# A change to a kernel

A Trainium2 kernel in Tile for eight cores. Each change is traced through the code before it is run; then its result is given, and at the end why.

## The inputs

From the reference program:

~~~python
kernel_name = 'mk_decoder_postln_d1_seqx_r4_689a29'
~~~

The reference program's inputs, by name, type and shape, before any split over the cores:

~~~text
x: bfloat16 [8, 256, 512]
fside_S2_0: bfloat16 [256]
ctx_2048: bfloat16 [8, 256, 512]
L0_attn_q1_w: bfloat16 [512, 512]
L0_attn_k1_w: bfloat16 [512, 512]
L0_attn_q2_w: bfloat16 [512, 512]
L0_attn_k2_w: bfloat16 [512, 512]
L0_attn_v_w: bfloat16 [512, 512]
L0_attn_o_w: bfloat16 [512, 512]
L0_attn_lambda_param: bfloat16 [16]
L0_xattn_k: bfloat16 [32, 512]
L0_ffn_w1: bfloat16 [1365, 512]
L0_ffn_w3: bfloat16 [1365, 512]
L0_ffn_w2: bfloat16 [512, 1365]
~~~

## The kernel

This version passes the check below.

~~~python
import math
import concourse.bass as bass
import concourse.tile as tile
from concourse import mybir
from concourse.libnrt import PhysicalAddress, get_dma_mask_from_physical, logical_to_physical_core_id
BF = mybir.dt.bfloat16
F32 = mybir.dt.float32
U16 = mybir.dt.uint16
ACT = mybir.ActivationFunctionType
ALU = mybir.AluOpType
AX = mybir.AxisListType
P = 128
GROUPS = [list(range(8))]
HID = 1365
CH = 126
NCH = 11
HS = 6 * CH
HP = NCH * CH
REST = HID - HS - 4 * CH
W1O, W3O = 0, HS
FF = 2 * HS + 16
MAGIC = 192.0
def input_shard_spec():
    ax = ("core_a", "core_b", "hbm")
    return {
        "x": (ax, None, None),
        "ctx_2048": (ax, None, None),
        "L0_ffn_w1": (None, ("core_a", "core_b")),
        "L0_ffn_w3": (None, ("core_a", "core_b")),
        "L0_ffn_w2": (ax, None),
    }
def kernel(tc, ins, outs):
    nc = tc.nc
    out = outs[0]
    x_d, ctx_d = ins["x"], ins["ctx_2048"]
    skip_d, lam_d, kc_d = ins["fside_S2_0"], ins["L0_attn_lambda_param"], ins["L0_xattn_k"]
    w1_d, w3_d, w2_d = ins["L0_ffn_w1"], ins["L0_ffn_w3"], ins["L0_ffn_w2"]
    WN = ["q1", "k1", "q2", "k2", "v", "o"]
    w_d = {n: ins["L0_attn_%s_w" % n] for n in WN}
    scale = 1.0 / math.sqrt(32.0)
    def rev(ap):
        st = [list(q) for q in ap.ap]
        return bass.AP(ap.tensor, ap.offset + (st[-1][1] - 1) * st[-1][0], st[:-1] + [[-st[-1][0], st[-1][1]]])
    import contextlib
    with contextlib.ExitStack() as es:
        cp = es.enter_context(tc.sbuf_pool(name="const", bufs=1))
        wk = es.enter_context(tc.sbuf_pool(name="work", bufs=2))
        b8 = es.enter_context(tc.sbuf_pool(name="big8", bufs=3))
        psM = es.enter_context(tc.psum_pool(name="psM", bufs=8))
        dp = es.enter_context(tc.tile_pool(name="dram", bufs=1, space=bass.MemoryType.DRAM))
        wz = cp.tile([P, 512], BF, name="wz")
        nc.vector.memset(wz[:], 0.0)
        ident = cp.tile([P, P], BF, name="ident")
        nc.gpsimd.affine_select(out=ident[:], in_=wz[:, 0:P], compare_op=ALU.not_equal, fill=1.0, base=0,
                                pattern=[[-1, P]], channel_multiplier=1)
        warm = psM.tile([P, 512], F32, name="psm")
        for i in range(6):
            nc.tensor.matmul(warm[:], lhsT=wz[:, 0:P], rhs=wz[:], start=True, stop=True)
        x_sb = cp.tile([P, 2, 512], BF, name="x_sb")
        nc.sync.dma_start(out=x_sb[:], in_=x_d[0].rearrange("(t p) d -> p t d", p=P))
        wn = {}
        for g in range(3):
            t = b8.tile([P, 2, 4, 512], BF, name="wn%d" % g, tag="big8")
            for j in range(2):
                wn[WN[2 * g + j]] = t[:, j]
        for lo, hi in ((0, 1), (1, 4)):
            for n in WN[:5]:
                nc.sync.dma_start(out=wn[n][:, lo:hi],
                                  in_=w_d[n][lo * P:hi * P, :].rearrange("(c p) d -> p c d", p=P))
        pid = nc.sync.partition_id()
        w13s = []
        half = pid % 2
        for w, nm in ((w1_d, "w1s"), (w3_d, "w3s")):
            t = cp.tile([CH, 6, P], BF, name=nm)
            nc.gpsimd.memset(t[96:CH, 4, :], 0.0)
            nc.gpsimd.memset(t[:, 5, :], 0.0)
            nc.sync.dma_start(
                out=t[:, 0:4, :], in_=w[bass.ds(half * HS, 4 * CH), :].rearrange("(c p) d -> p c d", p=CH)
            )
            nc.sync.dma_start(out=t[0:REST, 4, :], in_=w[bass.ds(half * HS + 4 * CH, REST), :])
            nc.sync.dma_start(out=t[REST:CH, 4, :], in_=w[4 * CH + REST:5 * CH, :], cond=half < 1)
            nc.sync.dma_start(out=t[:, 5, :], in_=w[5 * CH:HS, :], cond=half < 1)
            w13s.append(t)
        w1s, w3s = w13s
        w2s = cp.tile([64, HP], BF, name="w2s")
        nc.vector.memset(w2s[:, HID:HP], 0.0)
        nc.sync.dma_start(out=w2s[:, 0:HID], in_=w2_d[:, :])
        nc.sync.dma_start(out=wn["o"], in_=w_d["o"].rearrange("(c p) d -> p c d", p=P))
        ctx_sb = cp.tile([P, 2, 512], BF, name="ctx_sb")
        nc.sync.dma_start(out=ctx_sb[:], in_=ctx_d[0].rearrange("(t p) d -> p t d", p=P))
        skip_sb = cp.tile([P, 2], BF, name="skip_sb")
        with nc.allow_non_contiguous_dma(reason="256 values"):
            nc.sync.dma_start(out=skip_sb[:], in_=skip_d.rearrange("(t p) -> p t", p=P))
        lam_sb = cp.tile([P, 16], BF, name="lam_sb")
        nc.sync.dma_start(out=lam_sb[:], in_=bass.AP(lam_d, 0, [[0, P], [1, 16]]))
        ksb = cp.tile([32, 512], BF, name="ksb")
        nc.sync.dma_start(out=ksb[:], in_=kc_d[:, :])
        krev = cp.tile([32, 640], BF, name="krev")
        nc.gpsimd.memset(krev[:, 512:640], 0.0)
        nc.gpsimd.tensor_copy(out=krev[:, 0:512], in_=rev(ksb[:]))
        kpad = dp.tile([32, 640], BF, name="kpad")
        nc.sync.dma_start(out=kpad[:], in_=krev[:])
        G = cp.tile([P, 32, 512], BF, name="G")
        x1rep = cp.tile([P, 16, 512], BF, name="x1rep")
        def load_g(g):
            kp = kpad[:]
            nc.sync.dma_start(
                out=G[:, 8 * g:8 * g + 8, :],
                in_=bass.AP(kp.tensor, kp.offset + 8 * g * 640, [[1, P], [640, 8], [1, 512]]),
            )
        load_g(0)
        load_g(1)
        def load_rest():
            for h2 in range(2):
                for j in range(8):
                    nc.sync.dma_start(
                        out=x1rep[64 * h2 + 8 * j:64 * h2 + 8 * j + 8, :, :],
                        in_=bass.AP(ctx_d, 8 * h2 * 512, [[512, 8], [16 * 512, 16], [1, 512]]),
                    )
            load_g(2)
            load_g(3)
        ones = cp.tile([P, P], BF, name="ones")
        nc.vector.memset(ones[:], 1.0)
        onesf = cp.tile([P, P], F32, name="onesf")
        nc.vector.memset(onesf[:], 1.0)
        Bs = cp.tile([P, 16], BF, name="Bs")
        nc.gpsimd.affine_select(out=Bs[:], in_=ones[:, 0:16], compare_op=ALU.is_ge, fill=0.0, base=0,
                                pattern=[[-8, 16]], channel_multiplier=1)
        nc.gpsimd.affine_select(out=Bs[:], in_=Bs[:], compare_op=ALU.is_ge, fill=0.0, base=7,
                                pattern=[[8, 16]], channel_multiplier=-1)
        Sel = cp.tile([P, 2, 32], BF, name="Sel")
        nc.vector.memset(Sel[:], 0.0)
        for pp in range(2):
            nc.vector.tensor_copy(out=Sel[:, pp, 16 * pp:16 * pp + 16], in_=Bs[:])
        BD = cp.tile([P, 16, 8], BF, name="BD")
        nc.vector.tensor_copy(out=BD[:], in_=Bs[:].unsqueeze(2).to_broadcast([P, 16, 8]))
        mhalf = cp.tile([P, 1], F32, name="mhalf")
        nc.vector.memset(mhalf[:], -0.5)
        mmag = cp.tile([P, 1], F32, name="mmag")
        nc.vector.memset(mmag[:], -MAGIC)
        pmag = cp.tile([P, 1], F32, name="pmag")
        nc.vector.memset(pmag[:], MAGIC)
        pick = cp.tile([P, 2, P], BF, name="pick")
        gate = cp.tile([P, 1], F32, name="gate")
        pk = cp.tile([P, 2], F32, name="pk")
        nc.vector.tensor_reduce(out=pk[:], in_=ident[:].rearrange("p (i z) -> p z i", z=32)[:, 0:2, :], axis=AX.X,
                                op=ALU.add)
        nc.vector.tensor_copy(out=pick[:], in_=pk[:].unsqueeze(2).to_broadcast([P, 2, P]))
        negm = []
        for i in range(4):
            t = cp.tile([P, P], BF, name="negm%d" % i)
            nc.vector.memset(t[:], 0.0)
            negm.append(t)
        def tr(o, i):
            k = i.shape[0]
            nc.tensor.transpose(o, i, ident[:k, :k])
        xT = cp.tile([P, 4, 256], BF, name="xT")
        ps = psM.tile([P, 4, 256], BF, name="psm")
        for t in range(2):
            for c in range(4):
                tr(ps[:, c, t * P:(t + 1) * P], x_sb[:, t, c * P:(c + 1) * P])
        nc.vector.tensor_copy(out=xT[:], in_=ps[:])
        qk = {n: cp.tile([P, 4, 256], BF, name="p_" + n) for n in WN[:4]}
        va = cp.tile([P, 2, 16, 33], BF, name="va")
        nc.vector.memset(va[:, :, :, 32:33], 1.0)
        def proj_transpose(names, ec):
            k = len(names)
            w = wk.tile([P, 2, 4, P], BF, name="wTc", bufs=4)
            if ec == 0:
                for j, n in enumerate(names):
                    ps = psM.tile([P, 4, P], BF, name="psm")
                    for dc in range(4):
                        tr(ps[:, dc, :], wn[n][:, ec, dc * P:(dc + 1) * P])
                    if j:
                        nc.vector.tensor_copy(out=w[:, j], in_=ps[:])
                    else:
                        nc.scalar.copy(out=w[:, j], in_=ps[:])
                return w
            ps = psM.tile([P, 2, 4, P], BF, name="psm")
            for j, n in enumerate(names):
                for dc in range(4):
                    tr(ps[:, j, dc, :], wn[n][:, ec, dc * P:(dc + 1) * P])
            if ec < 2 and names[0] != "q2":
                nc.scalar.copy(out=w[:, 0:k], in_=ps[:, 0:k])
            else:
                nc.vector.tensor_copy(out=w[:, 0:k], in_=ps[:, 0:k])
            return w
        def proj_apply(names, ec, w):
            if names == ("v",):
                pp = psM.tile([P, 256], F32, name="psm")
                for t in range(2):
                    for dc in range(4):
                        nc.tensor.matmul(pp[:, t * P:(t + 1) * P], lhsT=xT[:, dc, t * P:(t + 1) * P],
                                         rhs=w[:, 0, dc, :], start=(dc == 0), stop=(dc == 3))
                nc.scalar.copy(out=va[:, :, 4 * ec:4 * ec + 4, 0:32],
                               in_=pp[:].rearrange("p (t h e) -> p t h e", t=2, h=4))
            else:
                if ec:
                    both = psM.tile([P, 2, 256], F32, name="psm")
                    pps = [both[:, j] for j in range(2)]
                else:
                    pps = [psM.tile([P, 256], F32, name="psm")[:] for j in range(2)]
                for j in range(2):
                    for dc in range(4):
                        nc.tensor.matmul(pps[j], lhsT=w[:, j, dc, :], rhs=xT[:, dc, :], start=(dc == 0), stop=(dc == 3))
                for j, n in enumerate(names):
                    if j and ec == 0:
                        nc.vector.tensor_copy(out=qk[n][:, ec, :], in_=pps[j])
                    else:
                        nc.scalar.copy(out=qk[n][:, ec, :], in_=pps[j])
        NAMES = {"a": ("q1", "k1"), "b": ("q2", "k2"), "v": ("v",)}
        held = {}
        def projections(seq):
            for op in seq.split():
                kind, m, ec = op[0], op[1], int(op[2])
                if kind == "T":
                    held[m, ec] = proj_transpose(NAMES[m], ec)
                else:
                    proj_apply(NAMES[m], ec, held.pop((m, ec)))
                yield
        wTo = cp.tile([P, 4, 512], BF, name="wTo")
        def transpose_o():
            for half in range(2):
                ps = psM.tile([P, 2, 512], BF, name="psm")
                for dd in range(2):
                    dc = half * 2 + dd
                    for ec in range(4):
                        tr(ps[:, dd, ec * P:(ec + 1) * P], wn["o"][:, ec, dc * P:(dc + 1) * P])
                nc.vector.tensor_copy(out=wTo[:, 2 * half:2 * half + 2, :], in_=ps[:])
                yield
        sums = cp.tile([P, 4], F32, name="sums")
        sc = cp.tile([P, 4], F32, name="sc")
        s23 = cp.tile([P, 1], F32, name="s23")
        own = cp.tile([P, FF], BF, name="own")
        own2 = cp.tile([P, NCH * 64], BF, name="own2")
        nc.gpsimd.memset(sums[:], 0.0)
        nc.gpsimd.memset(own2[96:P, :], 0.0)
        nc.gpsimd.memset(own[:, 2 * HS:FF], 0.0)
        fw = cp.tile([P, 8, FF], BF, name="fw")
        fw2 = cp.tile([P, 8, NCH * 64], BF, name="fw2")
        def ffn_weights():
            shards = ((w1s, CH, 6 * P), (w3s, CH, 6 * P), (w2s, 64, HP))
            def flat(i):
                return shards[i][0][:].rearrange("p c d -> p (c d)") if i < 2 else shards[i][0][:]
            def magnitudes(i):
                n, f = shards[i][1:]
                junk = wk.tile([P, NCH * P], BF, name="junk", tag="gT")
                nc.vector.tensor_scalar(out=junk[:n, :f].bitcast(U16), in0=flat(i).bitcast(U16), scalar1=0x7FFF,
                                        scalar2=None, op0=ALU.bitwise_and)
                return junk
            def add_up(i, junk):
                n, f = shards[i][1:]
                m = P if i < 2 else CH
                for c in range(f // m):
                    nc.tensor.matmul(pss[0:m, i:i + 1], lhsT=junk[:n, c * m:c * m + m], rhs=ones[:n, 0:1],
                                     start=(c == 0), stop=(c == f // m - 1))
            def transposed(i):
                t, n, m = ((w1s, 6, CH), (w3s, 6, CH), (w2s, NCH, 64))[i]
                ps = psM.tile([P, n, m], BF, name="psm")
                for c in range(n):
                    if i < 2:
                        tr(ps[:, c, :], t[:, c, :])
                    else:
                        tr(ps[0:CH, c, :], t[:, CH * c:CH * c + CH])
                return ps
            def collect(i, ps):
                n, o = ((P, own[:, 0:HS]), (P, own[:, HS:2 * HS]), (CH, own2[0:CH, :]))[i]
                nc.scalar.activation(out=o, in_=ps[0:n].rearrange("p a b -> p (a b)"), func=ACT.Identity,
                                     bias=mmag[0:n, :])
            def ternary(i):
                n = shards[i][1]
                v = flat(i)
                nc.vector.tensor_scalar(out=v, in0=v, scalar1=rsc[:n, i:i + 1], scalar2=MAGIC, op0=ALU.mult, op1=ALU.add)
                nc.vector.tensor_scalar(out=v, in0=v, scalar1=MAGIC - 1, scalar2=MAGIC + 1, op0=ALU.max, op1=ALU.min)
            s_own = cp.tile([1, 4], F32, name="s_own")
            s_all = cp.tile([1, 8, 4], F32, name="s_all")
            with tc.collective(replica_groups=GROUPS, shared_outs=[s_all[:]], sems=1, stream="s") as cc:
                j0 = magnitudes(0)
                yield
                pss = psM.tile([P, 4], F32, name="psm")
                add_up(0, j0)
                j1 = magnitudes(1)
                yield
                add_up(1, j1)
                j2 = magnitudes(2)
                yield
                add_up(2, j2)
                yield
                nc.vector.tensor_copy(out=sums[:, 0:2], in_=pss[:, 0:2])
                nc.vector.tensor_copy(out=sums[0:CH, 2:3], in_=pss[0:CH, 2:3])
                yield
                nc.tensor.matmul(pss[0:1, :], lhsT=onesf[:, 0:1], rhs=sums[:], start=True, stop=True)
                yield
                nc.vector.tensor_copy(out=s_own[:], in_=pss[0:1, :])
                inc = cc.remote_dma_broadcast_einops(s_all[:], s_own[:], remote_sem=cc.sems[0], repeat="R p f -> S p R f")
                cc.wait_inc(cc.sems[0], inc, acquire=[s_all[:]])
                nc.gpsimd.memset(G[:, 16:32:8, 0:1], 0.0)
                nc.gpsimd.memset(x1rep[:, 0, 0:1], 0.0)
                load_rest()
            yield
            with tc.collective(replica_groups=GROUPS, shared_outs=[fw[:], fw2[:]], sems=2, stream="w") as cc:
                s_red = cp.tile([1, 4], F32, name="s_red")
                nc.vector.tensor_reduce(out=s_red[:], in_=s_all[:].rearrange("p r f -> p f r"), axis=AX.X, op=ALU.add)
                yield
                psr = psM.tile([P, 4], F32, name="psm")
                nc.tensor.matmul(psr[:], lhsT=onesf[0:1, :], rhs=s_red[:], start=True, stop=True)
                yield
                nc.vector.tensor_scalar(out=sc[:], in0=psr[:], scalar1=1.0 / (HID * 512), scalar2=None, op0=ALU.mult)
                rsc = cp.tile([P, 4], F32, name="rsc")
                nc.vector.reciprocal(out=rsc[:, 0:3], in_=sc[:, 0:3])
                nc.vector.tensor_tensor(out=s23[:], in0=sc[:, 1:2], in1=sc[:, 2:3], op=ALU.mult)
                yield
                ternary(0)
                yield
                ternary(1)
                yield
                collect(0, transposed(0))
                yield
                collect(1, transposed(1))
                inc = cc.remote_dma_broadcast_einops(fw[:], own[:], remote_sem=cc.sems[0], repeat="R p f -> S p R f")
                cc.wait_inc(cc.sems[0], inc, acquire=[fw[:]])
                yield
                ternary(2)
                yield
                ps = transposed(2)
                yield
                collect(2, ps)
                inc = cc.remote_dma_broadcast_einops(fw2[:], own2[:], remote_sem=cc.sems[1], repeat="R p f -> S p R f")
                cc.wait_inc(cc.sems[1], inc, acquire=[fw2[:]])
            yield
        x2e = cp.tile([P, 2, 4, P, 8], BF, name="x2e")
        ctxs = cp.tile([P, 2, 512], BF, name="ctxs")
        cT = cp.tile([P, 2, 4, P], BF, name="cT")
        skf = cp.tile([P, 2], F32, name="skf")
        def ctx_layouts():
            ps = psM.tile([P, 2, 4, P], BF, name="psm")
            for t in range(2):
                for c in range(4):
                    tr(ps[:, t, c, :], ctx_sb[:, t, c * P:(c + 1) * P])
            nc.scalar.copy(out=cT[:], in_=ps[:])
            nc.vector.tensor_copy(out=skf[:], in_=skip_sb[:])
            for t in range(2):
                nc.vector.tensor_scalar(out=ctxs[:, t], in0=ctx_sb[:, t], scalar1=skf[:, t:t + 1], scalar2=None,
                                        op0=ALU.mult)
            for t in range(2):
                for c in range(4):
                    nc.gpsimd.tensor_copy(out=x2e[:, t, c], in_=cT[:, t, c].unsqueeze(2).to_broadcast([P, P, 8]))
                    yield
        class Norm:
            def __init__(self, *ys, act=False):
                self.ys, self.act = ys, act
                k = len(ys)
                self.st = wk.tile([P, k, 6], F32, name="st%d" % k)
                for i in range(k):
                    self.stats(i)
            def stats(self, i):
                nc.vector.bn_stats(out=self.st[:, i], in_=self.ys[i])
                if i < len(self.ys) - 1:
                    return
                self.mv = wk.tile([P, 2], F32, name="mv")
                nc.vector.bn_aggr(out=self.mv[:], in_=self.st[:].rearrange("p k s -> p (k s)"))
                ve = wk.tile([P, 1], F32, name="ve")
                nc.vector.tensor_scalar(out=ve[:], in0=self.mv[:, 1:2], scalar1=1e-5, scalar2=None, op0=ALU.add)
                self.rs = wk.tile([P, 1], F32, name="rs")
                nc.gpsimd.tensor_tensor(out=self.rs[:], in0=ve[:], in1=mhalf[:], op=ALU.pow)
                if self.act:
                    self.nb = wk.tile([P, 1], F32, name="nb")
                    nc.gpsimd.tensor_scalar(out=self.nb[:], in0=self.mv[:, 0:1], scalar1=self.rs[:], scalar2=-1.0,
                                            op0=ALU.mult, op1=ALU.mult)
            def on_dve(self, o, y):
                nc.vector.tensor_scalar(out=o, in0=y, scalar1=self.mv[:, 0:1], scalar2=self.rs[:], op0=ALU.subtract,
                                        op1=ALU.mult)
            def on_act(self, o, y):
                nc.scalar.activation(out=o, in_=y, func=ACT.Identity, scale=self.rs[:], bias=self.nb[:])
            def apply(self, o):
                self.on_act(o, self.ys[0])
        x1ns, x2ns, atts, zss, x2Ts, gTs, xvs, aTs, vTs, norms = ({} for _ in range(10))
        for t in range(2):
            atts[t] = wk.tile([P, 512], BF, name="att")
        class Pair:
            def __init__(self, k, ec, t, i0):
                self.k, self.ec, self.t, self.i0 = k, ec, t, i0
                self.tq = slice(t * P, (t + 1) * P)
            def scores(self, other):
                s1 = [psM.tile([P, 2, 256], F32, name="psm") for _ in range(2)]
                for a in range(2):
                    for i in range(2):
                        rg = slice(32 * (self.i0 + i), 32 * (self.i0 + i) + 32)
                        nc.tensor.matmul(s1[i][:, a, :], lhsT=qk["q%d" % (a + 1)][rg, self.ec, self.tq],
                                         rhs=qk["k%d" % (a + 1)][rg, self.ec, :], start=True, stop=True)
                        yield
                self.nm = negm[self.k % 4]
                for i in range(2):
                    if i and other:
                        other.combine()
                    c = 32 * (self.i0 + i)
                    nc.vector.tensor_reduce(out=self.nm[:, c:c + 2], in_=s1[i][:], axis=AX.X, op=ALU.max, negate=True)
            def maxes(self):
                pst = psM.tile([P, P], BF, name="psm")
                tr(pst[:], self.nm[:])
                self.nmT = wk.tile([P, P], BF, name="nmT", bufs=3)
                nc.scalar.copy(out=self.nmT[:], in_=pst[:])
            def probs(self):
                s2 = [psM.tile([P, 2, 2, P], F32, name="psm") for _ in range(2)]
                for a in range(2):
                    for kc in range(2):
                        for i in range(2):
                            rg = slice(32 * (self.i0 + i), 32 * (self.i0 + i) + 32)
                            nc.tensor.matmul(s2[i][:, a, kc, :],
                                             lhsT=qk["k%d" % (a + 1)][rg, self.ec, kc * P:(kc + 1) * P],
                                             rhs=qk["q%d" % (a + 1)][rg, self.ec, self.tq], start=True, stop=False)
                            if i:
                                yield
                        for i in range(2):
                            r = 32 * (self.i0 + i)
                            nc.tensor.matmul(s2[i][:, a, kc, :], lhsT=pick[r:r + 2, a, :],
                                             rhs=self.nmT[r:r + 2, :], start=False, stop=True)
                self.s2 = s2
            def exps(self, lo=0, hi=2):
                if lo == 0:
                    self.pT = wk.tile([P, 2, 2, 2, P], BF, name="pT", bufs=3)
                for i in range(lo, hi):
                    nc.scalar.activation(out=self.pT[:, i], in_=self.s2[i][:], func=ACT.Exp, scale=scale)
            def values(self, bank):
                av = bank[:, P:P + 132].rearrange("p (a i e) -> p a i e", a=2, i=2)
                h0 = 4 * self.ec + self.i0
                for i in range(2):
                    for a in range(2):
                        for kc in range(2):
                            nc.tensor.matmul(av[:, a, i, :], lhsT=self.pT[:, i, a, kc, :],
                                             rhs=va[:, kc, h0 + i, :], start=(kc == 0), stop=(kc == 1))
                rc = wk.tile([P, 2, 2], F32, name="rc")
                nc.vector.reciprocal(out=rc[:], in_=av[:, :, :, 32])
                self.av, self.rc, self.h0 = av, rc, h0
            def combine(self):
                av, rc, h0 = self.av, self.rc, self.h0
                tm = wk.tile([P, 2, 2, 32], F32, name="tm", bufs=3)
                nc.vector.tensor_tensor(out=tm[:], in0=av[:, :, :, 0:32],
                                        in1=rc[:].unsqueeze(3).to_broadcast([P, 2, 2, 32]), op=ALU.mult)
                nc.gpsimd.tensor_tensor(out=tm[:, 1], in0=tm[:, 1],
                                        in1=lam_sb[:, h0:h0 + 2].unsqueeze(2).to_broadcast([P, 2, 32]), op=ALU.mult)
                nc.gpsimd.tensor_tensor(out=atts[self.t][:, h0 * 32:h0 * 32 + 64].rearrange("p (i e) -> p i e", i=2),
                                        in0=tm[:, 0], in1=tm[:, 1], op=ALU.subtract)
        def out_transpose(t):
            pst = psM.tile([P, 4, P], BF, name="psm")
            for c in range(4):
                tr(pst[:, c, :], atts[t][:, c * P:(c + 1) * P])
            aTs[t] = wk.tile([P, 4, P], BF, name="aT")
            if t:
                nc.vector.tensor_copy(out=aTs[t][:], in_=pst[:])
            else:
                nc.scalar.copy(out=aTs[t][:], in_=pst[:])
        def out_project(t):
            po = psM.tile([P, 512], F32, name="psm")
            nc.tensor.matmul(po[:], lhsT=ident[:], rhs=x_sb[:, t], start=True, stop=False)
            for c in range(4):
                nc.tensor.matmul(po[:], lhsT=aTs[t][:, c, :], rhs=wTo[:, c, :], start=False, stop=(c == 3))
            norms[1, t] = lambda: Norm(po[:], act=True)
        def stats(i, t):
            norms[i, t] = norms[i, t]()
        def norm1(t):
            x1ns[t] = wk.tile([P, 512], BF, name="x1n")
            norms[1, t].apply(x1ns[t][:])
        def conv_transpose(t):
            x1n = x1ns[t]
            pst = psM.tile([P, 4, P], BF, name="psm")
            for c in range(4):
                tr(pst[:, c, :], x1n[:, c * P:(c + 1) * P])
            vTs[t] = wk.tile([P, 4, P], BF, name="vT", tag="aT")
            nc.scalar.copy(out=vTs[t][:], in_=pst[:])
        def conv_products(t):
            xvs[t] = wk.tile([P, 512], BF, name="xv")
            nc.vector.tensor_tensor(out=xvs[t][:], in0=x1ns[t][:], in1=ctxs[:, t], op=ALU.mult)
        def conv_outer(t, lo, hi):
            for c in range(lo, hi):
                kv = x2e[:, t, c].rearrange("p (h j) i -> p h j i", h=16)
                nc.vector.tensor_tensor(
                    out=kv, in0=kv,
                    in1=vTs[t][:, c].rearrange("p (h i) -> p h i", h=16).unsqueeze(2).to_broadcast([P, 16, 8, 8]),
                    op=ALU.mult)
        def conv_skip(t):
            pc = psM.tile([P, 512], F32, name="psm")
            nc.tensor.matmul(pc[:], lhsT=BD[:].rearrange("p a b -> p (a b)"), rhs=xvs[t][:], start=True, stop=True)
            zss[t] = wk.tile([P, 512], BF, name="zs")
            nc.vector.tensor_tensor(out=zss[t][:], in0=pc[:], in1=ctx_sb[:, t], op=ALU.mult)
        def conv_group(t, pps):
            ycs = [psM.tile([P, 512], F32, name="psm") for _ in pps]
            for mc in range(4):
                for yc, pp in zip(ycs, pps):
                    for h2 in range(2):
                        hl = 2 * pp + h2
                        nc.tensor.matmul(yc[64 * h2:64 * h2 + 64, 0:512 - mc * P],
                                         lhsT=x2e[:, t, mc, 8 * hl:8 * hl + 8, :].rearrange("p j i -> p (j i)"),
                                         rhs=G[:, 16 * t + hl, mc * P:512], start=(mc == 0), stop=(mc == 3))
                yield
            for yc, pp in zip(ycs, pps):
                conv_gate(t, pp, yc)
        def conv_gate(t, pp, yc):
            ys = wk.tile([P, 512], BF, name="ys", bufs=3)
            nc.scalar.copy(out=ys[:], in_=rev(yc[:]))
            xr = x1rep[:, 8 * t + pp]
            nc.vector.tensor_tensor(out=xr, in0=ys[:], in1=xr, op=ALU.mult)
        def conv_part(t, p2):
            for pp in (2 * p2, 2 * p2 + 1):
                for _ in conv_group(t, (pp,)):
                    pass
        def conv_sum(t):
            pz = psM.tile([P, 512], F32, name="psm")
            nc.tensor.matmul(pz[:], lhsT=ident[:], rhs=zss[t][:], start=True, stop=False)
            nc.tensor.matmul(pz[:], lhsT=ident[:], rhs=x1ns[t][:], start=False, stop=False)
            for pp in range(8):
                if pp == 4:
                    yield
                q = 32 * (pp % 4)
                pq = 2 * (pp % 4) + pp // 4
                nc.tensor.matmul(pz[q:q + 32, :], lhsT=Sel[:, pp // 4, :], rhs=x1rep[:, 8 * t + pq], start=False,
                                 stop=(pp >= 4))
            norms[2, t] = lambda: Norm(pz[:], act=(t == 0))
        def norm2(t):
            x2ns[t] = wk.tile([P, 512], BF, name="x2n")
            (norms[2, t].on_dve if t else norms[2, t].on_act)(x2ns[t][:], norms[2, t].ys[0])
        def ffn_pre(t):
            x2n = x2ns[t]
            pst = psM.tile([P, 4, P], BF, name="psm")
            for c in range(4):
                tr(pst[:, c, :], x2n[:, c * P:(c + 1) * P])
            x2Ts[t] = wk.tile([P, 4, P], BF, name="x2T", tag="aT")
            if t:
                nc.vector.tensor_copy(out=x2Ts[t][:], in_=pst[:])
            else:
                nc.scalar.copy(out=x2Ts[t][:], in_=pst[:])
            gTs[t] = wk.tile([P, NCH, P], BF, name="gT", tag="gT")
        def ffn_part(t, j0):
            n = min(4, NCH - j0)
            hh = [psM.tile([P, 4, P], F32, name="psm") for _ in range(2)]
            for u, off in enumerate((W1O, W3O)):
                for j in range(n):
                    for c in range(4):
                        o = off + CH * ((j0 + j) % 6)
                        nc.tensor.matmul(hh[u][:, j, :], lhsT=fw[:, 2 * c + (j0 + j) // 6, o:o + P],
                                         rhs=x2Ts[t][:, c, :], start=(c == 0), stop=(c == 3))
            sg = wk.tile([P, 4, P], BF, name="sg")
            nc.scalar.activation(out=sg[:, 0:n], in_=hh[0][:, 0:n], func=ACT.Silu, scale=sc[:, 0:1])
            nc.vector.scalar_tensor_tensor(out=gTs[t][:, j0:j0 + n], in0=hh[1][:, 0:n], scalar=s23[:], in1=sg[:, 0:n],
                                           op0=ALU.mult, op1=ALU.mult)
        def ffn_sum(t):
            parts = 1 + t
            n = 512 // parts
            pfs = []
            for i in range(parts):
                pf = psM.tile([P, n], F32, name="psm")
                nc.tensor.matmul(pf[:], lhsT=ident[:], rhs=x2ns[t][:, n * i:n * i + n], start=True, stop=False)
                for j in range(NCH):
                    nc.tensor.matmul(pf[:], lhsT=gTs[t][0:CH, j, :],
                                     rhs=fw2[0:CH, (n // 64) * i:(n // 64) * (i + 1), 64 * j:64 * j + 64],
                                     start=False, stop=(j == NCH - 1))
                pfs.append(pf[:])
            norms[3, t] = lambda: Norm(*pfs, act=True)
        def finish(t):
            fin = wk.tile([P, 512], BF, name="fin")
            norms[3, t].apply(fin[:])
            allo = b8.tile([P, 8, 512], BF, name="allo", tag="big8")
            with tc.collective(replica_groups=GROUPS, shared_outs=[allo[:]], sems=1, stream="o%d" % t) as cc:
                inc = cc.remote_dma_broadcast_einops(allo[:], fin[:], remote_sem=cc.sems[0], repeat="R p f -> S p R f")
                cc.wait_inc(cc.sems[0], inc, acquire=[allo[:]])
            nc.sync.dma_start(out=out[:, t * P:(t + 1) * P, :].rearrange("r p l -> p r l"), in_=allo[:])
        def exit_to_rank0(t):
            fin = wk.tile([P, 512], BF, name="fin")
            norm = norms[3, t]
            norm.on_dve(fin[:, 0:256], norm.ys[0])
            norm.on_act(fin[:, 256:512], norm.ys[1])
            nc.sync.dma_start(out=out[0, t * P:(t + 1) * P, :], in_=fin[:], cond=pid < 1)
            allo = b8.tile([P, 8, 512], BF, name="allo", tag="big8")
            with tc.collective(replica_groups=GROUPS, shared_outs=[allo[:]], sems=1, stream="o%d" % t) as cc:
                sem = cc.sems[0]
                for arm in tc.SwitchCoreId([mybir.EngineType.Pool]):
                    rank = arm.logical % 8
                    chip = arm.logical - rank
                    node = arm.node_id_4
                    to = logical_to_physical_core_id(chip, node)
                    pa = PhysicalAddress.from_phys(to, node_id=node)
                    if rank:
                        cc.remote_dma(allo[:, rank], fin[:], remote_sem=sem, pid=pa.pnc, routing_id=pa.rid,
                                      dma_engine_mask=get_dma_mask_from_physical(int(arm) % 128, to))
                    else:
                        cc.wait_entry_barrier(synchronizes=[allo[:]])
                        total = sum(get_dma_mask_from_physical(logical_to_physical_core_id(chip + r, node), to).bit_count()
                                    for r in range(1, 8))
                        cc.wait_inc(sem, total, acquire=[allo[:]])
            nc.sync.dma_start(out=out[1:8, t * P:(t + 1) * P, :].rearrange("r p l -> p r l"), in_=allo[:, 1:8],
                              cond=pid < 1)
        order = [(0, 0), (0, 1), (1, 0), (2, 0), (3, 0), (1, 1), (2, 1), (3, 1)]
        units = [Pair(k, *order[k // 2], 2 * (k % 2)) for k in range(16)]
        stream = projections("Ta0 Tb0 Tv0 Pa0 Pb0 Pv0 Ta1 Tb1 Tv1 Pa1 Pb1 Pv1 Ta2 Tb2 Tv2 Pa2 Pb2 Pv2 Ta3 Tb3 Tv3 Pa3 Pb3 Pv3")
        W, C, O = ffn_weights(), ctx_layouts(), transpose_o()
        def warm(n):
            ps = psM.tile([P, 512], F32, name="psm")
            for _ in range(n):
                nc.tensor.matmul(ps[:], lhsT=wz[:, 0:P], rhs=wz[:], start=True, stop=True)
        def call(f, *a):
            f(*a)
            yield
        p = stream
        c_ = call
        steps = {
            1: [p] * 2, 2: [p] * 2 + [W], 3: [p] * 2 + [W], 4: [p] * 3 + [W, C], 5: [p] * 3 + [W, C, C],
            6: [p] * 2 + [W, C, C], 7: [p] * 3 + [W, C, C], 8: [p] * 2 + [W, C, O], 9: [C, O],
            15: [c_(out_transpose, 0)],
        }
        post = {
            9: [W], 10: [W], 11: [W], 12: [W], 13: [W, W], 14: [W], 15: [c_(out_project, 0), c_(stats, 1, 0)],
        }
        warmers = {9: 3, 10: 5, 11: 5, 12: 6, 13: 6, 14: 6, 15: 4}
        def attend(k, dummies=0):
            bank = psM.tile([P, 512], F32, name="psm")
            for _ in range(dummies):
                nc.tensor.matmul(bank[:, 260:512], lhsT=wz[:, 0:P], rhs=wz[:, 0:252], start=True, stop=True)
            units[k].values(bank)
        def drain(g):
            for _ in g:
                pass
        engines = {mybir.EngineType.PE, mybir.EngineType.Activation, mybir.EngineType.DVE, mybir.EngineType.Pool}
        with tc.manual_schedule(engines=engines):
            for _ in range(5):
                next(stream)
            n = len(units)
            for k in range(n):
                if 5 <= k:
                    attend(k - 5, warmers.get(k, 0))
                for g in steps.get(k, []):
                    next(g, None)
                if 2 <= k:
                    units[k - 2].maxes()
                todo = []
                if 3 <= k:
                    todo.append(units[k - 3].probs())
                todo.append(units[k].scores(units[k - 5] if k >= 5 else None))
                while todo:
                    for g in list(todo):
                        if next(g, "end") == "end":
                            todo.remove(g)
                if 3 <= k:
                    units[k - 3].exps()
                for g in post.get(k, []):
                    next(g, None)
            units[14].maxes()
            drain(units[13].probs())
            units[13].exps()
            attend(11, 3)
            units[11].combine()
            units[15].maxes()
            drain(units[14].probs())
            norm1(0)
            attend(12, 3)
            units[12].combine()
            units[14].exps(0, 1)
            warm(2)
            conv_transpose(0)
            conv_outer(0, 0, 1)
            drain(units[15].probs())
            attend(13, 4)
            units[13].combine()
            units[14].exps(1, 2)
            units[15].exps()
            conv_outer(0, 1, 3)
            part = conv_group(0, range(4))
            next(part)
            attend(14)
            units[14].combine()
            attend(15)
            units[15].combine()
            conv_outer(0, 3, 4)
            conv_products(0)
            nc.scalar.activation(out=gate[:], in_=mhalf[:], func=ACT.Silu)
            for _ in range(3):
                next(part)
            out_transpose(1)
            conv_skip(0)
            drain(part)
            part = conv_group(0, (4, 5))
            for _ in range(4):
                next(part)
            out_project(1)
            stats(1, 1)
            drain(part)
            conv_part(0, 3)
            norm1(1)
            next(W)
            drain(conv_sum(0))
            stats(2, 0)
            conv_transpose(1)
            next(W)
            conv_outer(1, 0, 4)
            for g in (W, C, O):
                drain(g)
            norm2(0)
            part = conv_group(1, range(4))
            for _ in range(2):
                next(part)
            ffn_pre(0)
            conv_products(1)
            for _ in range(2):
                next(part)
            drain(part)
            conv_part(1, 2)
            conv_skip(1)
            conv_part(1, 3)
            ffn_part(0, 0)
            drain(conv_sum(1))
            stats(2, 1)
            ffn_part(0, 4)
            norm2(1)
            ffn_part(0, 8)
            ffn_sum(0)
            ffn_pre(1)
            stats(3, 0)
            finish(0)
            warm(2)
            ffn_part(1, 0)
            ffn_part(1, 4)
            ffn_part(1, 8)
            ffn_sum(1)
            stats(3, 1)
        exit_to_rank0(1)
~~~

## The check

Each version is built for the chip and then run in the instruction-level simulator with its race detector on. The run must end, and the outputs must be finite and agree with the reference within bounds. A version can fail by a data race, a semaphore race, a deadlock, NaN or inf, wrong values, a read of memory that it has not written, or a refusal by the build. The simulator fills memory that was never written with NaN and refuses most reads of bytes that still belong to an earlier tile. Tile gives a tile its slot at its first write; tiles of one tag take their slots in the order in which the code first writes them, while other ready work may be reordered; a deadlock over slots is found when the kernel is built. The race detector takes semaphore waits and drains, with what follows from them, as order. Queue order serves between TensorE's matmuls and transposes, except in the row-tile case below; on another engine it does not order a compute instruction's write after an earlier compute instruction's read, whatever the distance. It also counts as data races, when nothing orders them, two engines on one PSUM bank and 32-partition quadrant, reads included; two matmuls from different row tiles of one tiling mode into one bank and quadrant; and two Pool instructions in which different Q7 cores both read or both write the same 16 partitions, the cores being counted from each operand's start partition. A wait on an engine's compute instruction covers its earlier compute instructions. Most reads of SBUF or PSUM bytes last written under another tensor's name are refused, padding included.

## Change 1, to the kernel above

~~~diff
--- before.py
+++ after.py
@@ -381,7 +381,7 @@
             def __init__(self, k, ec, t, i0):
                 self.k, self.ec, self.t, self.i0 = k, ec, t, i0
                 self.tq = slice(t * P, (t + 1) * P)
-            def scores(self, other):
+            def scores(self):
                 s1 = [psM.tile([P, 2, 256], F32, name="psm") for _ in range(2)]
                 for a in range(2):
                     for i in range(2):
@@ -391,8 +391,6 @@
                         yield
                 self.nm = negm[self.k % 4]
                 for i in range(2):
-                    if i and other:
-                        other.combine()
                     c = 32 * (self.i0 + i)
                     nc.vector.tensor_reduce(out=self.nm[:, c:c + 2], in_=s1[i][:], axis=AX.X, op=ALU.max, negate=True)
             def maxes(self):
@@ -603,12 +601,12 @@
         p = stream
         c_ = call
         steps = {
-            1: [p] * 2, 2: [p] * 2 + [W], 3: [p] * 2 + [W], 4: [p] * 3 + [W, C], 5: [p] * 3 + [W, C, C],
-            6: [p] * 2 + [W, C, C], 7: [p] * 3 + [W, C, C], 8: [p] * 2 + [W, C, O], 9: [C, O],
-            15: [c_(out_transpose, 0)],
+            0: [p] * 2, 1: [p] * 2 + [W], 2: [p] * 2 + [W], 3: [p] * 3 + [W, C], 4: [p] * 3 + [W, C, C],
+            5: [p] * 2 + [W, C, C], 6: [p] * 3 + [W, C, C], 7: [p] * 2 + [W, C, O], 8: [C, O],
+            13: [c_(out_transpose, 0)], 15: [c_(conv_transpose, 0)],
         }
         post = {
-            9: [W], 10: [W], 11: [W], 12: [W], 13: [W, W], 14: [W], 15: [c_(out_project, 0), c_(stats, 1, 0)],
+            9: [W], 10: [W], 11: [W], 12: [W], 13: [W, W, c_(out_project, 0), c_(stats, 1, 0)], 14: [W, c_(norm1, 0)],
         }
         warmers = {9: 3, 10: 5, 11: 5, 12: 6, 13: 6, 14: 6, 15: 4}
         def attend(k, dummies=0):
@@ -625,42 +623,32 @@
                 next(stream)
             n = len(units)
             for k in range(n):
-                if 5 <= k:
-                    attend(k - 5, warmers.get(k, 0))
-                for g in steps.get(k, []):
-                    next(g, None)
+                todo = []
                 if 2 <= k:
-                    units[k - 2].maxes()
-                todo = []
-                if 3 <= k:
-                    todo.append(units[k - 3].probs())
-                todo.append(units[k].scores(units[k - 5] if k >= 5 else None))
+                    todo.append(units[k - 2].probs())
+                todo.append(units[k].scores())
                 while todo:
                     for g in list(todo):
                         if next(g, "end") == "end":
                             todo.remove(g)
+                if 2 <= k:
+                    units[k - 2].exps()
                 if 3 <= k:
-                    units[k - 3].exps()
+                    attend(k - 3, warmers.get(k, 0))
+                    units[k - 3].combine()
+                for g in steps.get(k, []):
+                    next(g, None)
+                if 1 <= k:
+                    units[k - 1].maxes()
                 for g in post.get(k, []):
                     next(g, None)
-            units[14].maxes()
-            drain(units[13].probs())
-            units[13].exps()
-            attend(11, 3)
-            units[11].combine()
+            drain(units[14].probs())
+            units[14].exps()
+            attend(13)
+            units[13].combine()
+            conv_outer(0, 0, 1)
             units[15].maxes()
-            drain(units[14].probs())
-            norm1(0)
-            attend(12, 3)
-            units[12].combine()
-            units[14].exps(0, 1)
-            warm(2)
-            conv_transpose(0)
-            conv_outer(0, 0, 1)
             drain(units[15].probs())
-            attend(13, 4)
-            units[13].combine()
-            units[14].exps(1, 2)
             units[15].exps()
             conv_outer(0, 1, 3)
             part = conv_group(0, range(4))
~~~

### Trace

1. The hunks, in order.
 - `scores(self)` loses `other` and the `other.combine()` between its two reduces. This touches DVE and Pool order, `tm` and `atts`.
 - `steps` moves one trip earlier, with `out_transpose(0)` at 13 and `conv_transpose(0)` at 15. `post` gains `out_project(0)` and `stats(1,0)` at 13 and `norm1(0)` at 14. These touch tags `psm`, `aT`, `x1n`, `st1`, `mv`, `rs`, `nb`.
 - The loop now runs `probs(k-2)` with `scores(k)`, then `exps(k-2)`, `attend(k-3)`, `combine(k-3)`, steps, `maxes(k-1)`, post. These touch `nmT`, `pT`, `negm`, `rc`, `tm`, `psm`.
 - The epilogue drops `units[14].maxes()`, `units[13].probs()` and `units[13].exps()`, `attend(11)` and `attend(12)` with their `combine()`, the dummies of `attend(13)`, `warm(2)`, `norm1(0)`, `conv_transpose(0)` and the split `exps`, and reorders the rest.

2. Does each unit go through every stage once, in dependency order?
 - Scores cover 0..15.
 - `maxes(k-1)` covers 0..14 in trips 1..15, and the epilogue has `units[15].maxes()`.
 - Probs cover 0..13 in trips 2..15, then 14 and 15 follow. `exps` follow each.
 - Attend covers 0..12 in trips 3..15, then 13, 14, 15, each with its `combine()`.
 - Trip 2 reads `nmT` of unit 0, set by `maxes(0)` at the end of trip 1. Trip 15 reads `nmT` of 13, set in trip 14. `probs(15)` follows `maxes(15)`.
 - Closed by the order of calls; no attribute (`s2`, `pT`, `nmT`, `av`) is used before its assignment.

3. Does the projection stream stay ahead, now that scores come before the steps of a trip? Five calls before the loop give Ta0 Tb0 Tv0 Pa0 Pb0. Then:
 - trip 0: Pv0 Ta1
 - trip 1: Tb1 Tv1
 - trip 2: Pa1 Pb1
 - trip 3: Pv1 Ta2 Tb2
 - trip 4: Tv2 Pa2 Pb2
 - trip 5: Pv2 Ta3
 - trip 6: Tb3 Tv3 Pa3
 - trip 7: Pb3 Pv3

 That is 5 + 19 = 24 items, all of them. `order[k // 2]` makes unit 4 the first with ec 1, unit 6 with ec 2, unit 8 with ec 3. `scores(4)` needs trip 2, `scores(6)` trip 4, `scores(8)` trip 7: each is strictly earlier. For values, `attend(0)` runs in trip 3 with `Pv0` from trip 0, `attend(4)` in trip 7 with `Pv1` from trip 3, `attend(6)` in trip 9 with `Pv2` from trip 5, `attend(8)` in trip 11 with `Pv3` from trip 7. Units 10 to 15 come later still. Closed.

4. Are the other generators advanced equally?
 - `W` had seven calls in steps 2..8, and has seven now in 1..7. The post calls number seven before and after, then two `next(W)` and the drain. Call 7 closes the "s" collective in trip 7; call 8, at post 9, reads `s_all`. The statements keep their order.
 - `C` has 1+2+2+2+1+1 = 9 calls in both versions, so all eight `x2e` copies are issued by trip 8.
 - `O` has two calls, at 7 and 8, filling both halves of `wTo`, well before `out_project(0)` at 13.
 - Tile derives the waits from these accesses. Closed.

5. Is `atts[0]` complete at `out_transpose(0)` in steps 13? The units with t = 0 are 0, 1, 4, 5, 6, 7, 8, 9. Unit 9 is attended and combined in trip 12, and steps 13 comes after `combine(10)`. The heads `h0 = 4*ec + i0`, two each, fill columns 0..511. Post 13 then runs `out_project(0)` and next `stats(1, 0)`, which turns the lambda into a `Norm`. Post 14 runs `norm1(0)`, and steps 15 runs `conv_transpose(0)` reading `x1ns[0]`. `call` is a generator, so nothing runs when the dict is built. For t = 1, units 2, 3 and 10..15 are all combined before `out_transpose(1)`. Closed.

6. Can PSUM slots run out with eight buffers? Within a trip, probs hold two `s2` tiles and scores two `s1` tiles. `pss` adds one from trip 2 to trip 7: five. The `s1` tiles end at their reduces and the `s2` tiles at `exps`, both before `attend` takes its bank, and that bank now ends at the immediately following `combine`. `proj_apply` adds at most two. `po` lives from post 13 to post 14: in trip 14 it makes five with `s1` and `s2`. In the epilogue `conv_group(0, range(4))` holds four and the banks of 14 and 15 one at a time: five. Every tile's last access precedes, in program order, the point where its slot would be required, so no wait runs backwards. Fewer banks are held than before.

7. SBUF rotation.
 - `pT` with `bufs=3`: `exps(k-2)` is written while `pT` of k-3 is live, two at once; at the end only 14 and 15.
 - `nmT` has one live of three.
 - `negm[k % 4]` is written by `scores(k)`, read in trip k+1 and rewritten in trip k+4. `k % 4` fixes `i0`, so the same columns are rewritten and the rest stay zero from the memset.
 - `tm` and `rc` end within the trip.
 - Tag `aT` is first written as aT0, vT0, aT1, vT1, x2T0, x2T1, with two slots. aT0 ends at `out_project(0)` before aT1; vT0 ends at `conv_outer(0, 3, 4)` before vT1.
 - `st1` and `mv` of norm (1,0) end in trip 13, `rs` and `nb` in trip 14.

 Closed.

8. Do the removed pieces carry a needed order? The removed `warm(2)` wrote a tile nobody reads. `attend(13)` without dummies writes columns 128..259 of its bank by `values`, and those are all that `combine` reads. The split `exps(0,1)` and `exps(1,2)` become one call, whose `lo == 0` still creates `pT`.

9. PSUM accumulation and row tiles under the new interleave. The page "PSUM — Partial Sum Buffer" in the Trainium skill says a `first_mm` matmul clears the written-bits of its whole bank in the written quadrants. Between the start of `s2[i][:, a, kc, :]` and its `pick` matmul, only the other `i`'s bank and, through the `yield`, an `s1` bank are written. No start lands in an open group's bank. Row tiles: each `s1[i]` and `s2[i]` bank takes only rows of 32*(i0+i), `pick[r:r + 2]` included. Dummies and `values` share the full-height mode. Before a slot passes on, its readers on DVE or ACT have waited for the PE. No conflict arises.

10. Pool and DVE neighbours. `combine` now directly follows `reciprocal`: `tm` on DVE reads `rc`, a same-engine dependence that Tile tracks. The two Pool instructions start at partition 0 over 128 partitions, so each Q7 core keeps its own 16 partitions. DVE runs `conv_outer(0, 0, 1)` after `conv_transpose(0)` of trip 15 and after all `x2e` copies. The first `next(part)` uses only chunk mc = 0, and chunks 1 to 3 are multiplied before the three later calls. Closed.

11. Weighing. No fault was met in data order, slots, PSUM groups or collective order. The riskiest new access is the earlier `out_transpose(0)` read of `atts[0]`, closed by `units[k - 3].combine()` in trip 12 for unit 9. Next is `probs(k-2)`, one trip after its maxima, closed by `units[k - 1].maxes()`. The internals of `manual_schedule` and of the collectives are not printed, which leaves a small remainder. The forecast is a pass.

Verdict before the run: it passes the check (chance of passing: 90 in 100).

### Result

The version passed the check.

## Why change 1 passed

A near version read memory that it had not written, or went out of bounds:

~~~text
concourse.bass_interp.WorkerFailure: Worker process crashed during simulation: 1 (exit code 1), 2 (exit code 1), 3 (exit code 1), 4 (exit code 1), 5 (exit code 1), 6 (exit code 1), 7 (exit code 1), 8 (exit code 1)
Worker 1 raised RuntimeError: Attempt to read data for sbuf tensor p_q2_218 (id: 40) accessed memory that's uninitialized
(The other workers' errors are in this exception's `raised`, and on stderr.)
~~~

From that version to this one:

~~~diff
--- before.py
+++ after.py
@@ -602,6 +602,6 @@
         c_ = call
         steps = {
-            1: [p] * 2, 2: [p] * 2 + [W], 3: [p] * 2 + [W], 4: [p] * 3 + [W, C], 5: [p] * 3 + [W, C, C],
-            6: [p] * 2 + [W, C, C], 7: [p] * 3 + [W, C, C], 8: [p] * 2 + [W, C, O], 9: [C, O],
+            0: [p] * 2, 1: [p] * 2 + [W], 2: [p] * 2 + [W], 3: [p] * 3 + [W, C], 4: [p] * 3 + [W, C, C],
+            5: [p] * 2 + [W, C, C], 6: [p] * 3 + [W, C, C], 7: [p] * 2 + [W, C, O], 8: [C, O],
             13: [c_(out_transpose, 0)], 15: [c_(conv_transpose, 0)],
         }
~~~

The change moves `scores(k)` ahead of `for g in steps.get(k, []):`, so whatever `scores(k)` reads must come from an earlier trip or from before the loop. Unit 8 is the first with `ec` 3, because `order[k // 2]` gives `(3, 0)`.

In the near version, `steps` kept its old keys 1 to 9. Five calls precede the loop; trips 1 to 7 make 2+2+2+3+3+2+3 = 17 more and end at Pa3. Pb3 was the first item of `8: [p] * 2 + [W, C, O]`, which runs after `scores(8)` in that trip. The `a` = 1 matmuls then read `qk["q2"][rg, 3, ...]` with no writer yet. The message names `p_q2_218` as uninitialized but not the reading instruction; by the count no other read of `q2` comes before its writer, so it is one of these matmuls.

With keys 1 to 9 one trip earlier, Pb3 runs in trip 7, before `scores(8)`. The other first uses are earlier still: Pb1 in trip 2 for unit 4, Pb2 in trip 4 for unit 6. In the passing kernel the steps of a trip ran before its `scores`, so trip 8 was early enough there.

The deciding rule comes from the check and its message: bytes must be written before they are read. The need for the earlier keys comes from the code.

On a chip. No chip run of this version is shown, and a pass in the simulator leaves that open.

The trace in hindsight. The forecast was right. Step 3 decided it: it counts 5 + 19 = 24 stream items, puts `Pb3 Pv3` in trip 7 and sets `scores(8)` after it; the recount agrees, and the near version shows what happens when that item falls in trip 8. The other counts also hold: nine `C` calls, seven `W` calls before the `post` of trip 9, unit 9 combined in trip 12. The run settles the doubt left in step 11 about unprinted internals of `manual_schedule` only for the simulator and this version. Step 6 rested partly on a general sentence about program order, not on a full slot list.

To carry over. When a change moves a consumer ahead of the step list of the same loop trip, recount the generator calls and check that each first use, the last chunk included, has its producer in an earlier trip.
